# A change to a kernel

A Trainium2 kernel in Tile for eight cores. Each change is traced through the code before it is run; then its result is given, and at the end why.

## The inputs

From the reference program:

~~~python
kernel_name = 'mk_flamingo_gated_d2_seqx_r4_9aa6df'
~~~

The reference program's inputs, by name, type and shape, before any split over the cores:

~~~text
x: bfloat16 [8, 256, 512]
ctx_512: bfloat16 [8, 256, 128]
g_xattn: bfloat16 [2]
g_ffn: bfloat16 [2]
L0_ffn_router_w: bfloat16 [512, 8]
L0_ffn_router_b: bfloat16 [8]
L0_ffn_expert_w: bfloat16 [8, 512, 512]
L0_ffn_expert_b: bfloat16 [8, 512]
L0_ffn_out_w: bfloat16 [512, 512]
L0_ffn_out_b: bfloat16 [512]
L1_xattn_Wq: bfloat16 [512, 512]
L1_xattn_Wkv_expand: bfloat16 [1024, 128]
L1_xattn_Wout: bfloat16 [512, 512]
L1_ffn_w_gate_up: bfloat16 [4096, 512]
L1_ffn_w_down: bfloat16 [512, 2048]
~~~

## The kernel

This version passes the check below.

~~~python
import contextlib
import concourse.bass as bass
import concourse.tile as tile
from concourse import mybir
from concourse.masks import make_identity
BF = mybir.dt.bfloat16
F32 = mybir.dt.float32
I32 = mybir.dt.int32
AF = mybir.ActivationFunctionType
ALU = mybir.AluOpType
AX = mybir.AxisListType
ET = mybir.EngineType
EPS = 1e-5
LIMIT = 70.0
SC0 = 0.25
SC1 = 1.0 / (32.0 ** 0.5)
def input_shard_spec():
    ax = ("core_a", "core_b", "hbm")
    return {"x": (ax, None, None), "ctx_512": (ax, None, None)}
def kernel(tc, ins, outs):
    nc = tc.nc
    out = outs[0]
    es = contextlib.ExitStack()
    with es:
        const = es.enter_context(tc.sbuf_pool(name="const", bufs=1))
        wts = es.enter_context(tc.sbuf_pool(name="wts", bufs=1))
        act = es.enter_context(tc.sbuf_pool(name="act", bufs=1))
        work = es.enter_context(tc.sbuf_pool(name="work", bufs=3))
        psS = es.enter_context(tc.psum_pool(name="psS", bufs=2))
        psM = es.enter_context(tc.psum_pool(name="psM", bufs=2))
        psT = es.enter_context(tc.psum_pool(name="psT", bufs=1))
        cur = [0]
        def bank(name, shape, dt=F32):
            return psT.tile(shape, dt, name=name, tag=f"T{cur[0]}")
        x_sb = act.tile([128, 2, 512], BF, name="x_sb")
        ctx_sb = act.tile([128, 2, 128], BF, name="ctx_sb")
        gts = const.tile([128, 4], BF, name="gts")
        nc.sync.dma_start(out=x_sb[:, 0, :], in_=ins["x"][0, 0:128, :])
        nc.scalar.dma_start(out=ctx_sb[:], in_=ins["ctx_512"][0].rearrange("(t p) c -> p t c", p=128))
        nc.sync.dma_start(out=x_sb[:, 1, :], in_=ins["x"][0, 128:256, :])
        nc.scalar.dma_start(out=gts[:, 0:2], in_=ins["g_xattn"][:].partition_broadcast(128))
        nc.sync.dma_start(out=gts[:, 2:4], in_=ins["g_ffn"][:].partition_broadcast(128))
        ctxT = act.tile([128, 1, 256], BF, name="ctxT")
        nc.sync.dma_start_transpose(out=ctxT[:], in_=ins["ctx_512"][0])
        wkvT = wts.tile([128, 1, 1024], BF, name="wkvT")
        nc.sync.dma_start_transpose(out=wkvT[:], in_=ins["L1_xattn_Wkv_expand"][:, :])
        eb_raw = wts.tile([32, 128], BF, name="eb_raw")
        nc.sync.dma_start(out=eb_raw[:], in_=ins["L0_ffn_expert_b"][:, :].rearrange("e (m p) -> (e m) p", p=128))
        rw = wts.tile([128, 4, 8], BF, name="rw")
        nc.sync.dma_start(out=rw[:], in_=ins["L0_ffn_router_w"][:, :].rearrange("(k p) e -> p k e", p=128))
        rb = wts.tile([1, 8], BF, name="rb")
        nc.sync.dma_start(out=rb[:], in_=ins["L0_ffn_router_b"][:].unsqueeze(0))
        ob = wts.tile([1, 512], BF, name="ob")
        nc.sync.dma_start(out=ob[:], in_=ins["L0_ffn_out_b"][:].unsqueeze(0))
        ew = [wts.tile([128, 4, 512], BF, name=f"ew{e}") for e in range(8)]
        for e in range(8):
            nc.sync.dma_start(out=ew[e][:], in_=ins["L0_ffn_expert_w"][e].rearrange("(k p) d -> p k d", p=128))
        ow = wts.tile([128, 4, 512], BF, name="ow")
        nc.sync.dma_start(out=ow[:], in_=ins["L0_ffn_out_w"][:, :].rearrange("(k p) d -> p k d", p=128))
        wqT = wts.tile([128, 4, 512], BF, name="wqT")
        nc.sync.dma_start_transpose(out=wqT[:], in_=ins["L1_xattn_Wq"][:, :])
        woT = wts.tile([128, 4, 512], BF, name="woT")
        nc.sync.dma_start_transpose(out=woT[:], in_=ins["L1_xattn_Wout"][:, :])
        guT = [wts.tile([128, 4, 1024], BF, name=f"guT{c}") for c in range(4)]
        wdT = [wts.tile([128, 8, 512], BF, name=f"wdT{c}") for c in range(2)]
        for c in (0, 2, 1, 3):
            nc.sync.dma_start_transpose(out=guT[c][:], in_=ins["L1_ffn_w_gate_up"][c * 1024:(c + 1) * 1024, :])
        for c in range(2):
            nc.sync.dma_start_transpose(out=wdT[c][:], in_=ins["L1_ffn_w_down"][:, c * 1024:(c + 1) * 1024])
        es.enter_context(tc.manual_schedule(engines={ET.PE, ET.Activation}))
        sched = contextlib.ExitStack()
        es.enter_context(sched)
        sched.enter_context(tc.manual_schedule(engines={ET.DVE, ET.Pool}))
        mhalf = const.tile([128, 1], F32, name="mhalf")
        nc.gpsimd.memset(mhalf[:], -0.5)
        ident = const.tile([128, 128], BF, name="ident")
        make_identity(nc, ident[:])
        ones1 = const.tile([1, 128], BF, name="ones1")
        nc.gpsimd.memset(ones1[:], 1.0)
        V0 = act.tile([128, 2, 8, 32], BF, name="V0")
        nc.gpsimd.memset(V0[:].rearrange("p a b c -> p (a b c)").bitcast(F32), 0.0)
        nc.gpsimd.memset(V0[:, :, :, 16:17], 1.0)
        V1 = act.tile([128, 2, 16, 33], BF, name="V1")
        nc.gpsimd.memset(V1[:, :, :, 32:33], 1.0)
        wz = const.tile([128, 512], BF, name="wz")
        nc.vector.memset(wz[:].bitcast(F32), 0.0)
        kpad = act.tile([128, 2, 2, 4, 32], BF, name="kpad")
        nc.vector.memset(kpad[:].rearrange("p a b c d -> p (a b c d)").bitcast(F32), 0.0)
        qpad = [act.tile([128, 2, 4, 4, 32], BF, name=f"qpad{t}") for t in range(2)]
        for t in range(2):
            nc.vector.memset(qpad[t][:].rearrange("p a b c d -> p (a b c d)").bitcast(F32), 0.0)
        gt32 = const.tile([128, 4], F32, name="gt32")
        tg_x = [gt32[:, 0:1], gt32[:, 1:2]]
        tg_f = [gt32[:, 2:3], gt32[:, 3:4]]
        tg_fh = const.tile([128, 1], F32, name="tg_fh")
        junk = const.tile([128, 1], F32, name="junk")
        nc.scalar.activation(out=junk[:], in_=mhalf[:], func=AF.Exp)
        warm = psS.tile([128, 512], F32, name="warm", tag="S")
        for i in range(8):
            nc.tensor.matmul(warm[:], lhsT=wz[:, 0:128], rhs=wz[:], start=True, stop=True)
        def rsqrt_var(mv, exact):
            rs = work.tile([128, 1], F32, name="rs", tag="rs")
            nc.vector.tensor_scalar(out=rs[:], in0=mv[:, 1:2], scalar1=EPS, scalar2=None, op0=ALU.add)
            if exact:
                nc.scalar.activation(out=rs[:], in_=rs[:], func=AF.Sqrt)
                nc.vector.reciprocal(out=rs[:], in_=rs[:])
            else:
                nc.gpsimd.tensor_tensor(out=rs[:], in0=rs[:], in1=mhalf[:], op=ALU.pow)
            return rs
        def aggr(st):
            mv = work.tile([128, 2], F32, name="mv", tag="mv")
            nc.vector.bn_aggr(out=mv[:], in_=st)
            return mv
        stat = [act.tile([128, 2], BF, name=f"stat{t}") for t in range(2)]
        statk = act.tile([128, 2, 2], BF, name="statk")
        KT = act.tile([128, 2, 256], BF, name="KT")
        QT = [act.tile([128, 2, 4, 128], BF, name=f"QT{t}") for t in range(2)]
        def q0_norm(t, mv, rs):
            xv = x_sb[:, t, :].rearrange("p (h r j d) -> p h j r d", h=2, r=4, j=4)
            for h in range(2):
                nc.vector.tensor_scalar(out=qpad[t][:, h, :, :, 0:16], in0=xv[:, h], scalar1=mv[:, 0:1], scalar2=rs[:],
                                        op0=ALU.subtract, op1=ALU.mult)
        def q0_T(t, h, eng):
            pq = bank("pq", [128, 4, 128], BF)
            for j in range(4):
                nc.tensor.transpose(pq[:, j, :], qpad[t][:, h, j].rearrange("p r d -> p (r d)"), ident[:])
            if eng == "act":
                nc.scalar.copy(out=QT[t][:, h], in_=pq[:])
            else:
                nc.vector.tensor_copy(out=QT[t][:, h], in_=pq[:])
        def sqmax(outcol, src, n, w):
            sq = work.tile([128, w], BF, name="sq", tag="sq")
            nc.vector.tensor_tensor(out=sq[:], in0=src, in1=src, op=ALU.mult)
            ssum = work.tile([128, n], F32, name="ssum", tag="ssum")
            nc.vector.tensor_reduce(out=ssum[:], in_=sq[:].rearrange("p (n d) -> p n d", n=n), axis=AX.X, op=ALU.add)
            nc.vector.tensor_reduce(out=outcol, in_=ssum[:], axis=AX.X, op=ALU.max)
        def stat_q0(t):
            qs = work.tile([128, 512], BF, name="qs", tag="qs", bufs=2)
            nc.gpsimd.tensor_copy(out=qs[:].rearrange("p (a d) -> p a d", d=16), in_=qpad[t][:].rearrange("p h j r d -> p (h j r) d")[:, :, 0:16])
            return qs
        def scores0(t, h, rp, kt, exact=None):
            s2 = psS.tile([128, 2, 4, 128], F32, name="s2", tag="S")
            for ri in range(2):
                r = rp * 2 + ri
                nc.tensor.matmul(s2[:, ri].rearrange("p j q -> p (j q)"), lhsT=KT[32 * r:32 * r + 32, h, kt * 128:(kt + 1) * 128],
                                 rhs=QT[t][32 * r:32 * r + 32, h].rearrange("p j q -> p (j q)"), start=True, stop=exact is None,
                                 tile_position=(32 * r, 0))
            if exact is not None:
                sel, negmT = exact
                for j in range(4):
                    for ri in range(2):
                        r = rp * 2 + ri
                        nc.tensor.matmul(s2[:, ri, j, :], lhsT=sel[32 * r:32 * r + 32, h * 4 + j, :],
                                         rhs=negmT[32 * r:32 * r + 32, :], start=False, stop=(j == 3), tile_position=(32 * r, 0))
            p = work.tile([128, 2, 4, 128], BF, name="p", tag="P", bufs=8)
            nc.scalar.activation(out=p[:], in_=s2[:], func=AF.Exp, scale=SC0)
            return p
        def av0(po, P, h):
            for kt in range(2):
                for r in range(4):
                    nc.tensor.matmul(po[32 * r:32 * r + 32, :], lhsT=V0[:, kt, h * 4 + r, :], rhs=P[r // 2][kt][:, r % 2].rearrange("p j q -> p (j q)"),
                                     start=(kt == 0), stop=(kt == 1), tile_position=(0, 32 * r))
        def po0():
            return psM.tile([128, 512], F32, name="po", tag="M")
        def normalize0(po, t, h, dst, st=None):
            oT = work.tile([128, 512], BF, name="oT", tag="oT", bufs=2)
            nc.vector.tensor_copy(out=oT[:], in_=po[:])
            pT = bank("pT", [128, 4, 4, 32], BF)
            for j in range(4):
                nc.tensor.transpose(pT[:, j].rearrange("p r d -> p (r d)"), oT[:, j * 128:(j + 1) * 128], ident[:])
            rc = work.tile([128, 4, 4], F32, name="rc", tag="rc")
            nc.vector.reciprocal(out=rc[:], in_=pT[:, :, :, 16])
            on = work.tile([128, 4, 4, 16], F32, name="on", tag="on", bufs=2)
            nc.vector.tensor_tensor(out=on[:].rearrange("p r j d -> p j r d"), in0=pT[:, :, :, 0:16],
                                    in1=rc[:].unsqueeze(3).to_broadcast([128, 4, 4, 16]), op=ALU.mult)
            nc.vector.tensor_tensor(out=dst[:, h * 256:(h + 1) * 256], in0=on[:].rearrange("p a b c -> p (a b c)"),
                                    in1=x_sb[:, t, h * 256:(h + 1) * 256], op=ALU.add)
            if st is not None:
                nc.vector.bn_stats(out=st[:, h, :], in_=dst[:, h * 256:(h + 1) * 256])
        def ln_a(src, st=None, exact=False):
            if st is None:
                st = work.tile([128, 6], F32, name="st", tag="st")
                nc.vector.bn_stats(out=st[:], in_=src)
                st = st[:]
            mv = aggr(st)
            return mv, rsqrt_var(mv, exact)
        def ln_b(src, ms):
            xn = work.tile([128, 512], BF, name="xn", tag="xn", bufs=2)
            nc.vector.tensor_scalar(out=xn[:], in0=src, scalar1=ms[0][:, 0:1], scalar2=ms[1][:], op0=ALU.subtract, op1=ALU.mult)
            return xn
        def ln_c(xn, xT):
            px = bank("px", [128, 4, 128], BF)
            for k in range(4):
                nc.tensor.transpose(px[:, k, :], xn[:, k * 128:(k + 1) * 128], ident[:])
            nc.vector.tensor_copy(out=xT[:], in_=px[:])
        eb = wts.tile([128, 32], F32, name="eb")
        def router_a(xT):
            lg = bank("lg", [128, 8])
            for k in range(4):
                nc.tensor.matmul(lg[:], lhsT=xT[:, k, :], rhs=rw[:, k, :], start=(k == 0), stop=False)
            nc.tensor.matmul(lg[:], lhsT=ones1[:], rhs=rb[:], start=False, stop=True)
            ls = work.tile([128, 8], F32, name="ls", tag="ls")
            nc.vector.tensor_copy(out=ls[:], in_=lg[:])
            mx = work.tile([128, 8], F32, name="mx", tag="mx")
            nc.vector.max(out=mx[:], in_=ls[:])
            dd = work.tile([128, 1], F32, name="dd", tag="dd")
            nc.vector.tensor_tensor(out=dd[:], in0=mx[:, 0:1], in1=mx[:, 1:2], op=ALU.subtract)
            return ls, mx, dd
        def router_b(R):
            nc.scalar.activation(out=R[2][:], in_=R[2][:], func=AF.Tanh, scale=0.5)
        def router_c(R):
            ls, mx, th = R
            c = work.tile([128, 1], F32, name="gc", tag="gc")
            nc.vector.tensor_scalar(out=c[:], in0=th[:], scalar1=-0.5, scalar2=0.5, op0=ALU.mult, op1=ALU.add)
            g1 = work.tile([128, 8], F32, name="g1", tag="g1")
            nc.vector.tensor_scalar(out=g1[:], in0=ls[:], scalar1=mx[:, 0:1], scalar2=th[:], op0=ALU.is_ge, op1=ALU.mult)
            g2 = work.tile([128, 8], F32, name="g2", tag="g2")
            nc.vector.tensor_scalar(out=g2[:], in0=ls[:], scalar1=mx[:, 1:2], scalar2=c[:], op0=ALU.is_ge, op1=ALU.mult)
            gb = work.tile([128, 8], BF, name="gb", tag="gb")
            nc.vector.tensor_tensor(out=gb[:], in0=g1[:], in1=g2[:], op=ALU.add)
            return gb
        def router_d(gb, Gb, eh):
            pg = bank("pg", [128, 4, 128])
            for e in range(4):
                nc.tensor.matmul(pg[:, e, :], lhsT=gb[:, eh * 4 + e:eh * 4 + e + 1].to_broadcast([128, 128]), rhs=ident[:], start=True, stop=True)
            nc.vector.tensor_copy(out=Gb[:, eh * 4:eh * 4 + 4, :], in_=pg[:])
        def exp_mm(e, xT, pool=None, tag="M"):
            ph = (psM if pool is None else pool).tile([128, 4, 128], F32, name="ph", tag=tag)
            for m in range(4):
                for k in range(4):
                    nc.tensor.matmul(ph[:, m, :], lhsT=ew[e][:, k, m * 128:(m + 1) * 128], rhs=xT[:, k, :], start=(k == 0), stop=(k == 3))
            return ph
        def exp_act(e, ph):
            h = work.tile([128, 4, 128], BF, name="h", tag="h", bufs=4)
            for m in range(4):
                nc.scalar.activation(out=h[:, m, :], in_=ph[:, m, :], func=AF.Gelu_apprx_tanh, bias=eb[:, e * 4 + m:e * 4 + m + 1])
            return h
        def exp_acc(e, h, Gb, acc, pool=None):
            gbc = Gb[:, e, :].unsqueeze(1).to_broadcast([128, 4, 128])
            eng, dst, first = (nc.gpsimd, pool, e == 1) if pool is not None and e in (1, 3, 5) else (nc.vector, acc, e == 0)
            if first:
                eng.tensor_tensor(out=dst[:], in0=h[:], in1=gbc, op=ALU.mult)
            else:
                eng.tensor_tensor(out=h[:], in0=h[:], in1=gbc, op=ALU.mult)
                eng.tensor_tensor(out=dst[:], in0=dst[:], in1=h[:], op=ALU.add)
            if pool is not None and e == 6:
                nc.vector.tensor_tensor(out=acc[:], in0=acc[:], in1=pool[:], op=ALU.add)
        def moe_mm(acc):
            po2 = bank("po2", [128, 512])
            for c in range(2):
                cs = slice(c * 256, (c + 1) * 256)
                nc.tensor.matmul(po2[:, cs], lhsT=ones1[:], rhs=ob[:, cs], start=True, stop=False)
                for m in range(4):
                    nc.tensor.matmul(po2[:, cs], lhsT=acc[:, m, :], rhs=ow[:, m, cs], start=False, stop=(m == 3))
            return po2
        def resid(po, scalar, src, dst):
            st = work.tile([128, 2, 6], F32, name="st2", tag="st2", bufs=4)
            for c in range(2):
                cs = slice(c * 256, (c + 1) * 256)
                nc.vector.scalar_tensor_tensor(out=dst[:, cs], in0=po[:, cs], scalar=scalar, in1=src[:, cs], op0=ALU.mult, op1=ALU.add)
                r = nc.vector.bn_stats(out=st[:, c, :], in_=dst[:, cs])
            return st, r.ins
        def moe_out(acc, x1t, dst):
            return resid(moe_mm(acc), tg_f[0], x1t, dst)[0]
        K1T = act.tile([128, 4, 256], BF, name="K1T")
        bones = const.tile([128, 4], BF, name="bones")
        def colmax(outcol, src):
            sq = work.tile([128, 4, 128], BF, name="sq1", tag="sq")
            nc.vector.tensor_tensor(out=sq[:], in0=src, in1=src, op=ALU.mult)
            pn = bank("pn", [128, 4, 4])
            for m in range(4):
                nc.tensor.matmul(pn[:, m, :], lhsT=sq[:, m, :], rhs=bones[:], start=True, stop=True)
            nc.vector.tensor_reduce(out=outcol, in_=pn[:], axis=AX.XY, op=ALU.max)
        def prep_k1(mp):
            pk1 = bank("pk1", [128, 2, 256])
            for mi in range(2):
                m = mp * 2 + mi
                nc.tensor.matmul(pk1[:, mi, :], lhsT=wkvT[:, 0, m * 128:(m + 1) * 128], rhs=ctxT[:, 0, :], start=True, stop=True)
            nc.vector.tensor_copy(out=K1T[:, mp * 2:mp * 2 + 2, :], in_=pk1[:])
        def prep_v1(t):
            pv = bank("pv", [128, 512])
            nc.tensor.matmul(pv[:], lhsT=ctxT[:, 0, t * 128:(t + 1) * 128], rhs=wkvT[:, 0, 512:1024], start=True, stop=True)
            nc.vector.tensor_copy(out=V1[:, t, :, 0:32], in_=pv[:].rearrange("p (h d) -> p h d", h=16))
        def q1(xT, Q1T):
            pq1 = bank("pq1", [128, 4, 128])
            for m in range(4):
                for k in range(4):
                    nc.tensor.matmul(pq1[:, m, :], lhsT=wqT[:, k, m * 128:(m + 1) * 128], rhs=xT[:, k, :], start=(k == 0), stop=(k == 3))
            nc.vector.tensor_copy(out=Q1T[:], in_=pq1[:])
        def s1_mm(t, Q1T, rp, kt, exact=None):
            s2 = psS.tile([128, 2, 4, 128], F32, name="s2b", tag="S")
            if kt == t:
                for ri in range(2):
                    nc.tensor.matmul(s2[:, ri], lhsT=ident[:], rhs=maskT[:].unsqueeze(1).to_broadcast([128, 4, 128]), start=True, stop=False)
            for m in range(4):
                for ri in range(2):
                    r = rp * 2 + ri
                    nc.tensor.matmul(s2[:, ri, m, :], lhsT=K1T[32 * r:32 * r + 32, m, kt * 128:(kt + 1) * 128],
                                     rhs=Q1T[32 * r:32 * r + 32, m, :], start=(kt != t), stop=exact is None and (kt != t or m == 3), tile_position=(32 * r, 0))
                    if exact is not None:
                        sel, negmT = exact
                        nc.tensor.matmul(s2[:, ri, m, :], lhsT=sel[32 * r:32 * r + 32, m, :],
                                         rhs=negmT[32 * r:32 * r + 32, :], start=False, stop=(kt != t or m == 3), tile_position=(32 * r, 0))
            return s2
        def s1_exp(s2):
            p = work.tile([128, 2, 4, 128], BF, name="p1", tag="P", bufs=8)
            nc.scalar.activation(out=p[:], in_=s2[:], func=AF.Exp, scale=SC1)
            return p
        def av1(t, P, rp, ri, po):
            r = rp * 2 + ri
            for m in range(4):
                for kt in range(t + 1):
                    nc.tensor.matmul(po[:, ri, m, :], lhsT=P[kt][:, ri, m, :], rhs=V1[:, kt, m * 4 + r, :], start=(kt == 0), stop=(kt == t))
        def norm1(po, rp, o_sb):
            ov = o_sb[:].rearrange("p (m r) d -> p r m d", r=4)
            rc = work.tile([128, 2, 4], F32, name="rc1", tag="rc1")
            nc.vector.reciprocal(out=rc[:], in_=po[:, :, :, 32])
            nc.vector.tensor_tensor(out=ov[:, rp * 2:rp * 2 + 2], in0=po[:, :, :, 0:32], in1=rc[:].unsqueeze(3).to_broadcast([128, 2, 4, 32]), op=ALU.mult)
        def o1_T(o_sb):
            px = bank("pxo", [128, 4, 128], BF)
            of = o_sb[:].rearrange("p h d -> p (h d)")
            for k in range(4):
                nc.tensor.transpose(px[:, k, :], of[:, k * 128:(k + 1) * 128], ident[:])
            O1T = work.tile([128, 4, 128], BF, name="O1T", tag="O1T", bufs=2)
            nc.vector.tensor_copy(out=O1T[:], in_=px[:])
            return O1T
        def o1_out(O1T, x2t, dst):
            po3 = bank("po3", [128, 512])
            for c in range(2):
                cs = slice(c * 256, (c + 1) * 256)
                for k in range(4):
                    nc.tensor.matmul(po3[:, cs], lhsT=O1T[:, k, :], rhs=woT[:, k, cs], start=(k == 0), stop=(k == 3))
            return resid(po3, tg_x[1], x2t, dst)
        def ffn_up(ip, xT):
            c, o = ip // 4, (ip % 4) * 256
            pgu = psM.tile([128, 2, 2, 128], F32, name="pgu", tag="M")
            for u in range(2):
                for i in range(2):
                    for k in range(4):
                        nc.tensor.matmul(pgu[:, u, i, :], lhsT=guT[u * 2 + c][:, k, o + i * 128:o + (i + 1) * 128], rhs=xT[:, k, :],
                                         start=(k == 0), stop=(k == 3))
            return pgu
        def ffn_h(ip, pgu, hT):
            th = work.tile([128, 2, 128], BF, name="th", tag="th")
            nc.scalar.activation(out=th[:], in_=pgu[:, 0], func=AF.Tanh, scale=0.5)
            sg = work.tile([128, 2, 128], BF, name="sg", tag="sg")
            nc.vector.scalar_tensor_tensor(out=sg[:], in0=th[:], scalar=1.0, in1=pgu[:, 0], op0=ALU.add, op1=ALU.mult)
            nc.vector.tensor_tensor(out=hT[:, ip * 2:ip * 2 + 2, :], in0=pgu[:, 1], in1=sg[:], op=ALU.mult)
        def ffn_down(ip, hT, pd):
            for it in (ip * 2, ip * 2 + 1):
                nc.tensor.matmul(pd[:], lhsT=hT[:, it, :], rhs=wdT[it // 8][:, it % 8, :], start=(it == 0), stop=(it == 15))
        def ffn_fin(pd, x3t, dst):
            nc.vector.scalar_tensor_tensor(out=dst, in0=pd[:], scalar=tg_fh[:], in1=x3t, op0=ALU.mult, op1=ALU.add)
        def unsafe():
            mx = work.tile([1, 8], F32, name="fmx", tag="fmx")
            for g, cols in enumerate(([stat[0][:, 0:1], stat[0][:, 1:2], stat[1][:, 0:1], stat[1][:, 1:2]],
                                      [statk[:, 0, 0:1], statk[:, 1, 0:1], statk[:, 0, 1:2], statk[:, 1, 1:2]])):
                pf = bank("pf", [1, 4, 128])
                for c in range(4):
                    nc.tensor.matmul(pf[:, c, :], lhsT=cols[c], rhs=ident[:], start=True, stop=True)
                nc.vector.tensor_reduce(out=mx[:, g * 4:g * 4 + 4], in_=pf[:], axis=AX.X, op=ALU.max)
            km = work.tile([1, 4], F32, name="fkm", tag="fkm")
            nc.vector.tensor_tensor(out=km[:].rearrange("p (a b) -> p a b", a=2), in0=mx[:].rearrange("p (a s b) -> p a s b", a=2, s=2)[:, :, 0],
                                    in1=mx[:].rearrange("p (a s b) -> p a s b", a=2, s=2)[:, :, 1], op=ALU.max)
            nc.vector.tensor_tensor(out=km[:, 0:2], in0=km[:, 0:2], in1=km[:, 2:4], op=ALU.mult)
            ov = work.tile([1, 2], F32, name="fov", tag="fov")
            for i, sc in enumerate((SC0, SC1)):
                nc.vector.tensor_scalar(out=ov[:, i:i + 1], in0=km[:, i:i + 1], scalar1=(LIMIT / sc) ** 2, scalar2=None, op0=ALU.is_gt)
            fl = act.tile([1, 1], I32, name="fl")
            nc.vector.tensor_tensor(out=fl[:], in0=ov[:, 0:1], in1=ov[:, 1:2], op=ALU.max)
            return fl
        maskT = const.tile([128, 128], BF, name="maskT")
        maskb = const.tile([128, 256], BF, name="maskb")
        def exact_path(t, dst, ep):
            sel = ep.tile([128, 8, 128], BF, name=f"sel{t}", tag="sel")
            selid = ep.tile([128, 8], F32, name=f"selid{t}", tag="selid")
            nc.vector.tensor_reduce(out=selid[:], in_=ident[:].rearrange("p (r c) -> p c r", r=4)[:, 0:8, :], axis=AX.X, op=ALU.add)
            nc.vector.tensor_copy(out=sel[:], in_=selid[:].unsqueeze(2).to_broadcast([128, 8, 128]))
            negm = ep.tile([128, 2, 4, 32], BF, name=f"negm{t}", tag="negm")
            nc.vector.memset(negm[:], 0.0)
            negmT = ep.tile([128, 2, 128], BF, name=f"negmT{t}", tag="negmT")
            for h in range(2):
                for jp in range(2):
                    for rp in range(2):
                        s1 = psS.tile([128, 2, 2, 256], F32, name="s1", tag="S")
                        for jj in range(2):
                            for ri in range(2):
                                r = rp * 2 + ri
                                nc.tensor.matmul(s1[:, ri, jj, :], lhsT=QT[t][32 * r:32 * r + 32, h, jp * 2 + jj, :],
                                                 rhs=KT[32 * r:32 * r + 32, h, :], start=True, stop=True, tile_position=(32 * r, 0))
                        nc.vector.tensor_reduce(out=negm[:, 0, rp * 2:rp * 2 + 2, h * 4 + jp * 2:h * 4 + jp * 2 + 2], in_=s1[:],
                                                axis=AX.X, op=ALU.max, negate=True)
            pm = bank("pm", [128, 128], BF)
            nc.tensor.transpose(pm[:], negm[:, 0].rearrange("p r d -> p (r d)"), ident[:])
            nc.vector.tensor_copy(out=negmT[:, 0, :], in_=pm[:])
            ex = (sel, negmT[:, 0, :])
            for h in range(2):
                po = po0()
                av0(po, [[scores0(t, h, rp, kt, ex) for kt in range(2)] for rp in range(2)], h)
                normalize0(po, t, h, x1[t][:])
            xT = work.tile([128, 4, 128], BF, name="xTe", tag="xT", bufs=3)
            ln_c(ln_b(x1[t][:], ln_a(x1[t][:], exact=True)), xT)
            R = router_a(xT)
            router_b(R)
            gb = router_c(R)
            Gb = work.tile([128, 8, 128], BF, name="Gbe", tag="Gb", bufs=2)
            acc = work.tile([128, 4, 128], BF, name="acce", tag="acc", bufs=2)
            for eh in range(2):
                router_d(gb, Gb, eh)
            for e in range(8):
                exp_acc(e, exp_act(e, exp_mm(e, xT)), Gb, acc)
            moe_out(acc, x1[t][:], x2[t][:])
            xT = work.tile([128, 4, 128], BF, name="xTe", tag="xT", bufs=3)
            ln_c(ln_b(x2[t][:], ln_a(x2[t][:], exact=True)), xT)
            Q1T = work.tile([128, 4, 128], BF, name="Q1Te", tag="Q1T", bufs=2)
            q1(xT, Q1T)
            nk = 128 * (t + 1)
            nmb = 512 // nk
            for mg in range(4 // nmb):
                for rp in range(2):
                    s1 = psS.tile([128, 2, nmb, nk], F32, name="s1b", tag="S")
                    for ri in range(2):
                        nc.tensor.matmul(s1[:, ri], lhsT=ident[:],
                                         rhs=maskb[:, 256 - nk:256].unsqueeze(1).to_broadcast([128, nmb, nk]), start=True, stop=False)
                    for mi in range(nmb):
                        m = mg * nmb + mi
                        for ri in range(2):
                            r = rp * 2 + ri
                            nc.tensor.matmul(s1[:, ri, mi, :], lhsT=Q1T[32 * r:32 * r + 32, m, :],
                                             rhs=K1T[32 * r:32 * r + 32, m, 0:nk], start=False, stop=(mi == nmb - 1), tile_position=(32 * r, 0))
                    nc.vector.tensor_reduce(out=negm[:, 1, rp * 2:rp * 2 + 2, mg * nmb:(mg + 1) * nmb], in_=s1[:], axis=AX.X, op=ALU.max, negate=True)
            pm = bank("pm1", [128, 128], BF)
            nc.tensor.transpose(pm[:], negm[:, 1].rearrange("p r d -> p (r d)"), ident[:])
            nc.vector.tensor_copy(out=negmT[:, 1, :], in_=pm[:])
            ex = (sel, negmT[:, 1, :])
            o_sb = work.tile([128, 16, 32], BF, name="o_sbe", tag="o_sb", bufs=2)
            for rp in range(2):
                P = [s1_exp(s1_mm(t, Q1T, rp, kt, ex)) for kt in range(t + 1)]
                po = bank("po1", [128, 2, 4, 33])
                for ri in range(2):
                    av1(t, P, rp, ri, po)
                norm1(po, rp, o_sb)
            o1_out(o1_T(o_sb), x2[t][:], x3[t][:])
            xT = work.tile([128, 4, 128], BF, name="xTe", tag="xT", bufs=3)
            ln_c(ln_b(x3[t][:], ln_a(x3[t][:], exact=True)), xT)
            hT = work.tile([128, 16, 128], BF, name="hTe", tag="hT", bufs=2)
            for ip in range(8):
                ffn_h(ip, ffn_up(ip, xT), hT)
            pd = bank("pd", [128, 512])
            for ip in range(8):
                ffn_down(ip, hT, pd)
            ffn_fin(pd, x3[t][:], dst)
        x1 = [act.tile([128, 512], F32, name=f"x1_{t}") for t in range(2)]
        x2 = [act.tile([128, 512], F32, name=f"x2_{t}") for t in range(2)]
        x3 = [act.tile([128, 512], F32, name=f"x3_{t}") for t in range(2)]
        mine = [act.tile([128, 512], BF, name=f"mine{t}") for t in range(2)]
        lowp = es.enter_context(nc.allow_low_precision(reason="0/1 selector, bound check"))
        def nt(nm, shape, dt=BF, tag=None, bufs=2):
            return work.tile(shape, dt, name=nm, tag=tag, bufs=bufs)
        st0 = [work.tile([128, 6], F32, name="st", tag="st") for t in range(2)]
        nc.vector.bn_stats(out=st0[0][:], in_=x_sb[:, 0, :])
        mv0 = aggr(st0[0][:])
        rs0 = rsqrt_var(mv0, False)
        nc.vector.bn_stats(out=st0[1][:], in_=x_sb[:, 1, :])
        for t in range(2):
            nc.vector.tensor_copy(out=kpad[:, t, :, :, 0:16], in_=ctx_sb[:, t, :].rearrange("p (h r d) -> p h r d", h=2, r=4))
        pk = bank("pk", [128, 2, 2, 128], BF)
        for t in range(2):
            for h in range(2):
                nc.tensor.transpose(pk[:, h, t, :], kpad[:, t, h].rearrange("p r d -> p (r d)"), ident[:])
        nc.scalar.activation(out=gt32[:], in_=gts[:], func=AF.Tanh)
        nc.scalar.copy(out=KT[:].rearrange("p h (t k) -> p h t k", t=2), in_=pk[:])
        q0_norm(0, mv0, rs0)
        q0_T(0, 0, "dve")
        mv1 = aggr(st0[1][:])
        rs1 = rsqrt_var(mv1, False)
        q0_T(0, 1, "dve")
        for t in range(2):
            nc.vector.tensor_scalar(out=V0[:, t, :, 0:16], in0=ctx_sb[:, t, :].rearrange("p (g d) -> p g d", g=8), scalar1=tg_x[0], scalar2=None, op0=ALU.mult)
        q0_norm(1, mv1, rs1)
        sched.close()
        nc.gpsimd.memset(maskT[:], 0.0)
        nc.gpsimd.affine_select(out=maskT[:], in_=maskT[:], compare_op=ALU.is_ge, fill=-1e30, base=0, pattern=[[1, 128]], channel_multiplier=-1)
        nc.gpsimd.memset(maskb[:], 0.0)
        nc.gpsimd.affine_select(out=maskb[:, 128:256], in_=maskb[:, 128:256], compare_op=ALU.is_ge, fill=-1e30,
                                base=0, pattern=[[-1, 128]], channel_multiplier=1)
        qs = [stat_q0(t) for t in range(2)]
        st1 = [nt("st1", [128, 2, 6], F32, "st1") for t in range(2)]
        xT1 = [nt("xT1", [128, 4, 128], BF, "xT", 3) for t in range(2)]
        Gb = [nt("Gb", [128, 8, 128], BF, "Gb") for t in range(2)]
        acc = [nt("acc", [128, 4, 128], BF, "acc") for t in range(2)]
        accP = [nt("accP", [128, 4, 128], BF, "accP") for t in range(2)]
        xT2 = [nt("xT2", [128, 4, 128], BF, "xT", 3) for t in range(2)]
        Q1T = [nt("Q1T", [128, 4, 128], BF, "Q1T") for t in range(2)]
        o_sb = [nt("o_sb", [128, 16, 32], BF, "o_sb") for t in range(2)]
        xT3 = [nt("xT3", [128, 4, 128], BF, "xT", 3) for t in range(2)]
        hT = [nt("hT", [128, 16, 128], BF, "hT") for t in range(2)]
        def l0(t):
            for h in range(2):
                po = po0()
                for rp in range(2):
                    av0(po, [scores0(t, h, rp, kt) for kt in range(2)], rp, h)
                normalize0(po, t, h, x1[t][:], st1[t])
        def ln(src, xT, st=None):
            ln_c(ln_b(src, ln_a(src, st)), xT)
        def router(t):
            R = router_a(xT1[t])
            router_b(R)
            gb = router_c(R)
            router_d(gb, Gb[t], 0)
            router_d(gb, Gb[t], 1)
        def experts(t, es_):
            for e in es_:
                exp_acc(e, exp_act(e, exp_mm(e, xT1[t])), Gb[t], acc[t])
        def on(t):
            cur[0] = t
        pairs = [(t, h, rp) for t in range(2) for h in range(2) for rp in range(2)]
        PO, PP = {}, {}
        def av_half(b, kt):
            t, h = b // 2, b % 2
            if kt == 0:
                PO[b] = po0()
            for r in range(4):
                nc.tensor.matmul(PO[b][32 * r:32 * r + 32, :], lhsT=V0[:, kt, h * 4 + r, :], rhs=PP[b][r // 2][kt][:, r % 2].rearrange("p j q -> p (j q)"),
                                 start=(kt == 0), stop=(kt == 1), tile_position=(0, 32 * r))
        def fin0(b):
            t, h = b // 2, b % 2
            on(t)
            normalize0(PO[b], t, h, x1[t][:], st1[t])
        for b in range(4):
            t, h = b // 2, b % 2
            PP[b] = [[None, None], [None, None]]
            for i in range(4):
                PP[b][i // 2][i % 2] = scores0(t, h, i // 2, i % 2)
                if b == 0:
                    on(1)
                    if i < 2:
                        q0_T(1, i, "dve")
                    elif i == 2:
                        peb = bank("peb", [128, 32], BF)
                        nc.tensor.transpose(peb[:], eb_raw[:], ident[0:32, 0:32])
                        nc.vector.tensor_copy(out=eb[:], in_=peb[:])
                elif i == 1 or i == 2:
                    av_half(b - 1, i - 1)
                elif i == 3:
                    fin0(b - 1)
                on(0)
                if b == 3 and i == 2:
                    ln(x1[0][:], xT1[0], st1[0][:])
        ph = {}
        R = router_a(xT1[0])
        ph[0, 0] = exp_mm(0, xT1[0], psS, "S")
        router_b(R)
        gb = router_c(R)
        av_half(3, 0)
        av_half(3, 1)
        ph[0, 1] = exp_mm(1, xT1[0], psS, "S")
        fin0(3)
        on(0)
        router_d(gb, Gb[0], 0)
        router_d(gb, Gb[0], 1)
        ph[0, 2] = exp_mm(2, xT1[0])
        on(1)
        ln_c_args = (x1[1][:], xT1[1], st1[1][:])
        for e in range(8):
            if e > 2:
                ph[0, e] = exp_mm(e, xT1[0])
            if e == 3:
                ln(*ln_c_args)
            elif e == 5:
                R = router_a(xT1[1])
            exp_acc(e, exp_act(e, ph[0, e]), Gb[0], acc[0], accP[0])
            if e == 6:
                router_b(R)
                gb = router_c(R)
                router_d(gb, Gb[1], 0)
                router_d(gb, Gb[1], 1)
        S = []
        for e in range(3):
            ph[1, e] = exp_mm(e, xT1[1], *((psS, "S") if e < 2 else ()))
        for e in range(8):
            if e > 2:
                ph[1, e] = exp_mm(e, xT1[1])
            if e == 0:
                on(0)
                st2 = moe_out(acc[0], x1[0][:], x2[0][:])
                ms = ln_a(None, st2[:])
                on(1)
                prep_k1(0)
            elif e == 1:
                xn = ln_b(x2[0][:], ms)
                on(1)
                prep_k1(1)
            elif e == 2:
                prep_v1(0)
            elif e == 3:
                on(1)
                prep_v1(1)
            elif e == 5:
                on(0)
                ln_c(xn, xT2[0])
            elif e == 6:
                q1(xT2[0], Q1T[0])
            elif e == 7:
                S = [s1_mm(0, Q1T[0], rp, 0) for rp in range(2)]
            exp_acc(e, exp_act(e, ph[1, e]), Gb[1], acc[1], accP[1])
        def av_mm(t, rp, P):
            po1 = bank("po1", [128, 2, 4, 33])
            for ri in range(2):
                av1(t, P, rp, ri, po1)
            return po1
        def busy(n):
            w = psM.tile([128, 512], F32, name="w", tag="M")
            for _ in range(n):
                nc.tensor.matmul(w[:], lhsT=wz[:, 0:128], rhs=wz[:], start=True, stop=True)
        sched.enter_context(tc.manual_schedule(engines={ET.DVE, ET.Pool}))
        P0 = [[s1_exp(S[rp])] for rp in range(2)]
        busy(3)
        on(1)
        po2 = moe_mm(acc[1])
        on(0)
        pa = av_mm(0, 0, P0[0])
        busy(1)
        pb = psM.tile([128, 2, 4, 33], F32, name="po1m", tag="M")
        for ri in range(2):
            av1(0, P0[1], 1, ri, pb)
        st2 = resid(po2, tg_f[0], x1[1][:], x2[1][:])[0]
        norm1(pa, 0, o_sb[0])
        norm1(pb, 1, o_sb[0])
        ms = ln_a(None, st2[:])
        busy(2)
        O1T = o1_T(o_sb[0])
        busy(2)
        xn = ln_b(x2[1][:], ms)
        st2 = o1_out(O1T, x2[0][:], x3[0][:])[0]
        ms = ln_a(None, st2[:])
        on(1)
        ln_c(xn, xT2[1])
        q1(xT2[1], Q1T[1])
        on(0)
        xn = ln_b(x3[0][:], ms)
        ln_c(xn, xT3[0])
        busy(2)
        sched.close()
        SB = [s1_mm(1, Q1T[1], 0, kt) for kt in range(2)]
        P1 = [[s1_exp(SB[0]), s1_exp(SB[1])], [None, None]]
        def ffn(t, hook):
            pd = None
            for ip in range(8):
                pgu = ffn_up(ip, xT3[t])
                ffn_h(ip, pgu, hT[t])
                hook(ip)
                on(t)
                if ip >= 2:
                    if pd is None:
                        pd = bank("pd", [128, 512])
                    ffn_down(ip - 2, hT[t], pd)
            ffn_down(6, hT[t], pd)
            ffn_down(7, hT[t], pd)
            ffn_fin(pd, x3[t][:], mine[t][:])
        def hook0(ip):
            on(1)
            if ip == 0:
                P1[1][0] = s1_exp(s1_mm(1, Q1T[1], 1, 0))
                norm1(av_mm(1, 0, P1[0]), 0, o_sb[1])
            elif ip == 1:
                P1[1][1] = s1_exp(s1_mm(1, Q1T[1], 1, 1))
            elif ip == 2:
                norm1(av_mm(1, 1, P1[1]), 1, o_sb[1])
                st["O"] = o1_T(o_sb[1])
            elif ip == 3:
                st["st"], st["late"] = o1_out(st["O"], x2[1][:], x3[1][:])
                st["ms"] = ln_a(None, st["st"][:])
            elif ip == 5:
                ln_c(ln_b(x3[1][:], st["ms"]), xT3[1])
                with tc.issue_after(st["late"]):
                    nc.vector.tensor_scalar(out=tg_fh[:], in0=tg_f[1], scalar1=0.5, scalar2=None, op0=ALU.mult)
        def hook1(ip):
            on(0)
            if ip == 0:
                with tc.issue_after(st["late"]):
                    nc.vector.tensor_reduce(out=bones[:], in_=ident[:].rearrange("p (r c) -> p r c", r=4), axis=AX.X, op=ALU.add)
                    for t in range(2):
                        sqmax(stat[t][:, 0:1], qs[t][:], 32, 512)
                        sqmax(statk[:, 0, t:t + 1], ctx_sb[:, t, :], 8, 128)
            elif ip < 3:
                t = ip - 1
                with tc.issue_after(st["late"]):
                    colmax(stat[t][:, 1:2], Q1T[t][:])
                    colmax(statk[:, 1, t:t + 1], K1T[:, :, t * 128:(t + 1) * 128])
            elif ip == 3:
                st["fl"] = unsafe()
        st = {}
        ffn(0, hook0)
        ffn(1, hook1)
        v = nc.values_load(st["fl"][0:1, 0:1], engines=(ET.PE, ET.Activation, ET.DVE), min_val=0, max_val=1,
                           skip_runtime_bounds_check_because="0/1 compare result")
        with tc.If(v != 0, preferred_fallthrough_block=False):
            with tc.sbuf_pool(name="ex", bufs=1) as ep:
                for t in range(2):
                    exact_path(t, mine[t][:], ep)
        gat = es.enter_context(tc.sbuf_pool(name="gat", bufs=1))
        every = [gat.tile([128, 8, 512], BF, name=f"every{t}") for t in range(2)]
        with tc.collective(replica_groups=[list(range(8))], shared_outs=[e[:] for e in every], sems=2) as cc:
            for t in range(2):
                inc = cc.remote_dma_broadcast_einops(every[t][:], mine[t][:], remote_sem=cc.sems[t], repeat="R p f -> S p R f")
                cc.wait_inc(cc.sems[t], inc, acquire=[every[t][:]])
        for t in range(2):
            nc.sync.dma_start(out=out[:, :, :].rearrange("r (t p) f -> t p r f", t=2)[t], in_=every[t][:])
~~~

## The check

Each version is built for the chip and then run in the instruction-level simulator with its race detector on. The run must end, and the outputs must be finite and agree with the reference within bounds. A version can fail by a data race, a semaphore race, a deadlock, NaN or inf, wrong values, a read of memory that it has not written, or a refusal by the build. The simulator fills memory that was never written with NaN and refuses most reads of bytes that still belong to an earlier tile. Tile gives a tile its slot at its first write; tiles of one tag take their slots in the order in which the code first writes them, while other ready work may be reordered; a deadlock over slots is found when the kernel is built. The race detector takes semaphore waits and drains, with what follows from them, as order. Queue order serves between TensorE's matmuls and transposes, except in the row-tile case below; on another engine it does not order a compute instruction's write after an earlier compute instruction's read, whatever the distance. It also counts as data races, when nothing orders them, two engines on one PSUM bank and 32-partition quadrant, reads included; two matmuls from different row tiles of one tiling mode into one bank and quadrant; and two Pool instructions in which different Q7 cores both read or both write the same 16 partitions, the cores being counted from each operand's start partition. A wait on an engine's compute instruction covers its earlier compute instructions. Most reads of SBUF or PSUM bytes last written under another tensor's name are refused, padding included.

## Change 1, to the kernel above

~~~diff
--- before.py
+++ after.py
@@ -264,19 +264,20 @@
             return resid(moe_mm(acc), tg_f[0], x1t, dst)[0]
         K1T = act.tile([128, 4, 256], BF, name="K1T")
         bones = const.tile([128, 4], BF, name="bones")
-        def colmax(outcol, src):
-            sq = work.tile([128, 4, 128], BF, name="sq1", tag="sq")
+        def col_a(src):
+            sq = work.tile([128, 4, 128], BF, name="sq1", tag="h", bufs=4)
             nc.vector.tensor_tensor(out=sq[:], in0=src, in1=src, op=ALU.mult)
+            return sq
+        def col_b(sq, outcol):
             pn = bank("pn", [128, 4, 4])
             for m in range(4):
                 nc.tensor.matmul(pn[:, m, :], lhsT=sq[:, m, :], rhs=bones[:], start=True, stop=True)
             nc.vector.tensor_reduce(out=outcol, in_=pn[:], axis=AX.XY, op=ALU.max)
-        def prep_k1(mp):
-            pk1 = bank("pk1", [128, 2, 256])
-            for mi in range(2):
-                m = mp * 2 + mi
-                nc.tensor.matmul(pk1[:, mi, :], lhsT=wkvT[:, 0, m * 128:(m + 1) * 128], rhs=ctxT[:, 0, :], start=True, stop=True)
-            nc.vector.tensor_copy(out=K1T[:, mp * 2:mp * 2 + 2, :], in_=pk1[:])
+        def prep_k1(t):
+            pk1 = bank("pk1", [128, 4, 128])
+            for m in range(4):
+                nc.tensor.matmul(pk1[:, m, :], lhsT=wkvT[:, 0, m * 128:(m + 1) * 128], rhs=ctxT[:, 0, t * 128:(t + 1) * 128], start=True, stop=True)
+            nc.vector.tensor_copy(out=K1T[:, :, t * 128:(t + 1) * 128], in_=pk1[:])
         def prep_v1(t):
             pv = bank("pv", [128, 512])
             nc.tensor.matmul(pv[:], lhsT=ctxT[:, 0, t * 128:(t + 1) * 128], rhs=wkvT[:, 0, 512:1024], start=True, stop=True)
@@ -351,14 +352,16 @@
                 nc.tensor.matmul(pd[:], lhsT=hT[:, it, :], rhs=wdT[it // 8][:, it % 8, :], start=(it == 0), stop=(it == 15))
         def ffn_fin(pd, x3t, dst):
             nc.vector.scalar_tensor_tensor(out=dst, in0=pd[:], scalar=tg_fh[:], in1=x3t, op0=ALU.mult, op1=ALU.add)
+        def flag_a(g):
+            cols = ([stat[0][:, 0:1], stat[0][:, 1:2], stat[1][:, 0:1], stat[1][:, 1:2]],
+                    [statk[:, 0, 0:1], statk[:, 1, 0:1], statk[:, 0, 1:2], statk[:, 1, 1:2]])[g]
+            pf = bank("pf", [1, 4, 128])
+            for c in range(4):
+                nc.tensor.matmul(pf[:, c, :], lhsT=cols[c], rhs=ident[:], start=True, stop=True)
+            nc.vector.tensor_reduce(out=fmx[:, g * 4:g * 4 + 4], in_=pf[:], axis=AX.X, op=ALU.max)
+        fmx = const.tile([1, 8], F32, name="fmx")
         def unsafe():
-            mx = work.tile([1, 8], F32, name="fmx", tag="fmx")
-            for g, cols in enumerate(([stat[0][:, 0:1], stat[0][:, 1:2], stat[1][:, 0:1], stat[1][:, 1:2]],
-                                      [statk[:, 0, 0:1], statk[:, 1, 0:1], statk[:, 0, 1:2], statk[:, 1, 1:2]])):
-                pf = bank("pf", [1, 4, 128])
-                for c in range(4):
-                    nc.tensor.matmul(pf[:, c, :], lhsT=cols[c], rhs=ident[:], start=True, stop=True)
-                nc.vector.tensor_reduce(out=mx[:, g * 4:g * 4 + 4], in_=pf[:], axis=AX.X, op=ALU.max)
+            mx = fmx
             km = work.tile([1, 4], F32, name="fkm", tag="fkm")
             nc.vector.tensor_tensor(out=km[:].rearrange("p (a b) -> p a b", a=2), in0=mx[:].rearrange("p (a s b) -> p a s b", a=2, s=2)[:, :, 0],
                                     in1=mx[:].rearrange("p (a s b) -> p a s b", a=2, s=2)[:, :, 1], op=ALU.max)
@@ -459,12 +462,14 @@
             return work.tile(shape, dt, name=nm, tag=tag, bufs=bufs)
         st0 = [work.tile([128, 6], F32, name="st", tag="st") for t in range(2)]
         nc.vector.bn_stats(out=st0[0][:], in_=x_sb[:, 0, :])
+        for t in range(2):
+            nc.vector.tensor_copy(out=kpad[:, t, :, :, 0:16], in_=ctx_sb[:, t, :].rearrange("p (h r d) -> p h r d", h=2, r=4))
         mv0 = aggr(st0[0][:])
         rs0 = rsqrt_var(mv0, False)
         nc.vector.bn_stats(out=st0[1][:], in_=x_sb[:, 1, :])
-        for t in range(2):
-            nc.vector.tensor_copy(out=kpad[:, t, :, :, 0:16], in_=ctx_sb[:, t, :].rearrange("p (h r d) -> p h r d", h=2, r=4))
+        cur[0] = 1
         pk = bank("pk", [128, 2, 2, 128], BF)
+        cur[0] = 0
         for t in range(2):
             for h in range(2):
                 nc.tensor.transpose(pk[:, h, t, :], kpad[:, t, h].rearrange("p r d -> p (r d)"), ident[:])
@@ -534,20 +539,25 @@
                 PP[b][i // 2][i % 2] = scores0(t, h, i // 2, i % 2)
                 if b == 0:
                     on(1)
-                    if i < 2:
-                        q0_T(1, i, "dve")
-                    elif i == 2:
-                        peb = bank("peb", [128, 32], BF)
-                        nc.tensor.transpose(peb[:], eb_raw[:], ident[0:32, 0:32])
-                        nc.vector.tensor_copy(out=eb[:], in_=peb[:])
+                    if i >= 2:
+                        q0_T(1, i - 2, "dve")
                 elif i == 1 or i == 2:
                     av_half(b - 1, i - 1)
-                elif i == 3:
+                elif i == 3 and b > 1:
                     fin0(b - 1)
+                if b == 2 and i == 0:
+                    fin0(0)
                 on(0)
                 if b == 3 and i == 2:
                     ln(x1[0][:], xT1[0], st1[0][:])
+                if b == 1 and i == 3:
+                    on(1)
+                    prep_k1(0)
+                    peb = bank("peb", [128, 32], BF)
+                    nc.tensor.transpose(peb[:], eb_raw[:], ident[0:32, 0:32])
+                    nc.vector.tensor_copy(out=eb[:], in_=peb[:])
         ph = {}
+        on(0)
         R = router_a(xT1[0])
         ph[0, 0] = exp_mm(0, xT1[0], psS, "S")
         router_b(R)
@@ -558,52 +568,48 @@
         fin0(3)
         on(0)
         router_d(gb, Gb[0], 0)
+        ph[0, 2] = exp_mm(2, xT1[0])
+        on(0)
         router_d(gb, Gb[0], 1)
-        ph[0, 2] = exp_mm(2, xT1[0])
-        on(1)
-        ln_c_args = (x1[1][:], xT1[1], st1[1][:])
+        ms1 = ln_a(None, st1[1][:])
         for e in range(8):
             if e > 2:
                 ph[0, e] = exp_mm(e, xT1[0])
-            if e == 3:
-                ln(*ln_c_args)
+            exp_acc(e, exp_act(e, ph[0, e]), Gb[0], acc[0], accP[0])
+            if e == 2:
+                xn1 = ln_b(x1[1][:], ms1)
             elif e == 5:
+                on(1)
+                ln_c(xn1, xT1[1])
+            elif e == 6:
                 R = router_a(xT1[1])
-            exp_acc(e, exp_act(e, ph[0, e]), Gb[0], acc[0], accP[0])
-            if e == 6:
-                router_b(R)
-                gb = router_c(R)
+        router_b(R)
+        gb = router_c(R)
+        S, hh = [], {}
+        for e in range(8):
+            ph[1, e] = exp_mm(e, xT1[1], *((psS, "S") if e < 2 else ()))
+            if e == 1:
+                on(0)
+                po2 = moe_mm(acc[0])
+                on(1)
                 router_d(gb, Gb[1], 0)
+                st2 = resid(po2, tg_f[0], x1[0][:], x2[0][:])[0]
+                ms = ln_a(None, st2[:])
+            elif e == 2:
+                on(1)
                 router_d(gb, Gb[1], 1)
-        S = []
-        for e in range(3):
-            ph[1, e] = exp_mm(e, xT1[1], *((psS, "S") if e < 2 else ()))
-        for e in range(8):
-            if e > 2:
-                ph[1, e] = exp_mm(e, xT1[1])
-            if e == 0:
-                on(0)
-                st2 = moe_out(acc[0], x1[0][:], x2[0][:])
-                ms = ln_a(None, st2[:])
-                on(1)
-                prep_k1(0)
-            elif e == 1:
                 xn = ln_b(x2[0][:], ms)
-                on(1)
-                prep_k1(1)
-            elif e == 2:
-                prep_v1(0)
-            elif e == 3:
-                on(1)
-                prep_v1(1)
-            elif e == 5:
+            elif e == 4:
                 on(0)
                 ln_c(xn, xT2[0])
-            elif e == 6:
+            elif e == 5:
                 q1(xT2[0], Q1T[0])
             elif e == 7:
                 S = [s1_mm(0, Q1T[0], rp, 0) for rp in range(2)]
-            exp_acc(e, exp_act(e, ph[1, e]), Gb[1], acc[1], accP[1])
+            hh[e] = exp_act(e, ph[1, e])
+            if e > 0:
+                for f in ((0, 1) if e == 1 else (e,)):
+                    exp_acc(f, hh[f], Gb[1], acc[1], accP[1])
         def av_mm(t, rp, P):
             po1 = bank("po1", [128, 2, 4, 33])
             for ri in range(2):
@@ -615,35 +621,38 @@
                 nc.tensor.matmul(w[:], lhsT=wz[:, 0:128], rhs=wz[:], start=True, stop=True)
         sched.enter_context(tc.manual_schedule(engines={ET.DVE, ET.Pool}))
         P0 = [[s1_exp(S[rp])] for rp in range(2)]
-        busy(3)
         on(1)
+        prep_v1(0)
+        busy(2)
         po2 = moe_mm(acc[1])
         on(0)
         pa = av_mm(0, 0, P0[0])
+        norm1(pa, 0, o_sb[0])
         busy(1)
         pb = psM.tile([128, 2, 4, 33], F32, name="po1m", tag="M")
         for ri in range(2):
             av1(0, P0[1], 1, ri, pb)
+        norm1(pb, 1, o_sb[0])
+        busy(1)
+        on(0)
+        O1T = o1_T(o_sb[0])
         st2 = resid(po2, tg_f[0], x1[1][:], x2[1][:])[0]
-        norm1(pa, 0, o_sb[0])
-        norm1(pb, 1, o_sb[0])
         ms = ln_a(None, st2[:])
-        busy(2)
-        O1T = o1_T(o_sb[0])
-        busy(2)
+        st2 = o1_out(O1T, x2[0][:], x3[0][:])[0]
         xn = ln_b(x2[1][:], ms)
-        st2 = o1_out(O1T, x2[0][:], x3[0][:])[0]
         ms = ln_a(None, st2[:])
         on(1)
+        prep_v1(1)
         ln_c(xn, xT2[1])
+        prep_k1(1)
+        on(0)
+        xn = ln_b(x3[0][:], ms)
+        on(1)
         q1(xT2[1], Q1T[1])
         on(0)
-        xn = ln_b(x3[0][:], ms)
         ln_c(xn, xT3[0])
-        busy(2)
         sched.close()
-        SB = [s1_mm(1, Q1T[1], 0, kt) for kt in range(2)]
-        P1 = [[s1_exp(SB[0]), s1_exp(SB[1])], [None, None]]
+        P1 = [[None, None], [None, None]]
         def ffn(t, hook):
             pd = None
             for ip in range(8):
@@ -655,24 +664,27 @@
                     if pd is None:
                         pd = bank("pd", [128, 512])
                     ffn_down(ip - 2, hT[t], pd)
+            if t == 0:
+                on(1)
+                ln_c(st["xn"], xT3[1])
             ffn_down(6, hT[t], pd)
             ffn_down(7, hT[t], pd)
             ffn_fin(pd, x3[t][:], mine[t][:])
         def hook0(ip):
             on(1)
             if ip == 0:
-                P1[1][0] = s1_exp(s1_mm(1, Q1T[1], 1, 0))
+                P1[0] = [s1_exp(s1_mm(1, Q1T[1], 0, kt)) for kt in range(2)]
+            elif ip == 2:
+                P1[1] = [s1_exp(s1_mm(1, Q1T[1], 1, kt)) for kt in range(2)]
                 norm1(av_mm(1, 0, P1[0]), 0, o_sb[1])
-            elif ip == 1:
-                P1[1][1] = s1_exp(s1_mm(1, Q1T[1], 1, 1))
-            elif ip == 2:
+            elif ip == 4:
                 norm1(av_mm(1, 1, P1[1]), 1, o_sb[1])
+            elif ip == 5:
                 st["O"] = o1_T(o_sb[1])
-            elif ip == 3:
+            elif ip == 6:
                 st["st"], st["late"] = o1_out(st["O"], x2[1][:], x3[1][:])
                 st["ms"] = ln_a(None, st["st"][:])
-            elif ip == 5:
-                ln_c(ln_b(x3[1][:], st["ms"]), xT3[1])
+                st["xn"] = ln_b(x3[1][:], st["ms"])
                 with tc.issue_after(st["late"]):
                     nc.vector.tensor_scalar(out=tg_fh[:], in0=tg_f[1], scalar1=0.5, scalar2=None, op0=ALU.mult)
         def hook1(ip):
@@ -681,14 +693,17 @@
                 with tc.issue_after(st["late"]):
                     nc.vector.tensor_reduce(out=bones[:], in_=ident[:].rearrange("p (r c) -> p r c", r=4), axis=AX.X, op=ALU.add)
                     for t in range(2):
+                        st["q", t] = col_a(Q1T[t][:])
+                        st["k", t] = col_a(K1T[:, :, t * 128:(t + 1) * 128])
                         sqmax(stat[t][:, 0:1], qs[t][:], 32, 512)
                         sqmax(statk[:, 0, t:t + 1], ctx_sb[:, t, :], 8, 128)
-            elif ip < 3:
-                t = ip - 1
-                with tc.issue_after(st["late"]):
-                    colmax(stat[t][:, 1:2], Q1T[t][:])
-                    colmax(statk[:, 1, t:t + 1], K1T[:, :, t * 128:(t + 1) * 128])
-            elif ip == 3:
+            elif 3 <= ip < 5:
+                col_b(st["q", ip - 3], stat[ip - 3][:, 1:2])
+            elif 5 <= ip < 7:
+                col_b(st["k", ip - 5], statk[:, 1, ip - 5:ip - 4])
+                flag_a(0) if ip == 6 else None
+            elif ip == 7:
+                flag_a(1)
                 st["fl"] = unsafe()
         st = {}
         ffn(0, hook0)
~~~

### Trace

1. Hunks in order.
 - `colmax` splits into `col_a` (a square in tag "h", bufs=4, on DVE) and `col_b` (`pn` in a T bank).
 - `prep_k1(t)` now covers one key half for all four m.
 - `unsafe` splits into `flag_a(g)` plus a const tile `fmx` [1,8].
 - The `kpad` copies move up, and `pk` goes to tag T1.
 - In the b loop, `q0_T(1,·)` moves to i=2,3, `fin0(0)` moves to b=2 i=0, and `prep_k1(0)` and `peb` move to b=1 i=3.
 - In the expert loops, the t=1 layernorm is spread out, `router_b/c` come after the loop, and `moe_mm(acc[0])` and `router_d` move to e=1 and e=2. `exp_acc` for e=0 is delayed by one trip.
 - The manual section gains `prep_v1(0)`, `prep_v1(1)` and `prep_k1(1)`, and is reordered.
 - `hook0` and `hook1` are re-timed, and `ln_c` for `xT3[1]` comes after the ffn(0) loop.

2. Do names and shapes hold? `sq` [128,4,128] BF equals `h` in shape and dtype. `fmx` is bound after `def flag_a` but before any call, so the closure resolves. `col_b(st["q", ip - 3], stat[ip - 3][:, 1:2])` passes its arguments in the defined order. `pk1` [128,4,128] F32 is 2048 bytes, one bank. Its four matmuls each use `start=True` on disjoint columns and nothing accumulates, so the cleared written-bits do no harm.

3. The start. `pk` takes T1 and is read by the ACT copy into `KT`. `pq` for (0,0) and (0,1) take T0. The next T1 tile is `pq` of `q0_T(1,0)` at b=0 i=2, which waits on that ACT copy; ACT issues it before any Exp of the scores. DVE order is bn_stats, two kpad copies, aggr, add, bn_stats, then q0_norm. The kpad copies depend only on the ctx DMA and the memset. No cycle.

4. The b loop by hand.
 - b=0: scores at i=0..3, `q0_T(1,0)` at i=2, `q0_T(1,1)` at i=3. `QT[1]` is first read at b=2, so both halves are written.
 - b=1: `av_half(0,0)` and `av_half(0,1)` at i=1,2. At i=3 neither `fin0` condition holds; `on(1)`, `pk1` and `peb` go through T1 in turn.
 - b=2: i=0 gives `fin0(0)` with pT on T0, then PO[1] takes the second M slot, and i=3 gives `fin0(1)`.
 - b=3: PO[2] needs PO[0]'s slot, freed by the `oT` copy at b=2. At i=2 `ln(x1[0]...)` reads both halves of x1[0], written by `fin0(0)` and `fin0(1)`. i=3 gives `fin0(2)`.
 
 Every block finishes once, `fin0(3)` after the loop.

5. Could the eight "P" slots jam with the later `fin0`? `fin0` reads PO, not P. The ninth P (b=2 i=0) needs PP[0][0][0], whose reader is `av_half(0,0)` at b=1. P tiles of b=3 need PP[1], read at b=2 i=1 and i=2. The (rp=0, kt=1) tile at b=3 i=1 follows `av_half(1,1)` on the PE queue. Closed.

6. Is `eb` ready for the first Gelu? `peb` is copied by DVE in code before `exp_act(0, ...)`, which is only reached after the b loop; Tile orders the read after that write.

7. First expert loop. M slots run PO[2], PO[3], ph[0,2], ph[0,3]; `ph[0,2]` waits on the `fin0(2)` copy and `ph[0,3]` on the `fin0(3)` copy, neither of which needs a later PE instruction. `xn1` at e=2 uses `ms1` from `st1[1]`, filled by `fin0(2)` and `fin0(3)`. At e=5 `ln_c` takes T1, and at e=6 `lg` takes T1 after the px copy. `dd` is passed through Tanh after all eight Gelus; nothing needs it before that.

8. Second loop, the suspect being Gb[1] arriving late while h has four slots. ACT runs `exp_act(1,0)` and `(1,1)`. PE at e=1 runs `ph[1,1]`, `moe_mm(acc[0])` on T0 and `router_d(gb, Gb[1], 0)` on T1. `moe_mm` waits for acc[0], whose last input is h(0,7), issued on ACT before `router_b`. `gb` needs that Tanh, also already issued. So Gb[1] columns 0..3 are produced without any h slot of t=1. At e=1 the loop runs f=0,1: DVE writes acc first, Pool writes accP first. At e=2 `router_d(...,1)` precedes `exp_acc(4)` in code, so columns 4..7 are written before their read. At e=6 acc takes accP after e=1,3,5. No circular wait, and each expert is added once.

9. Layer-1 reads for t=0. `s1_mm(0, Q1T[0], rp, 0)` reads `K1T[..., m, 0:128]` for all m; `prep_k1(0)` wrote `K1T[:, :, 0:128]`. The two S tiles take the slots of ph[1,0] and ph[1,1], read by ACT at e=0 and e=1. `av_mm(0,...)` reads only `V1[:, 0]`: columns 0..31 from `prep_v1(0)`, column 32 from the Pool memset.

10. The manual section pins PE, ACT, DVE and Pool, so orders must be compatible. PE: pv, w, po2, pa, w, pb, w, px(o1), po3, pv1, px, pk1, pq1, px(T0). DVE: pv copy, norm1(pa), norm1(pb), O1T copy, resid(po2), stats, resid(po3), ln_b, stats, pv1 copy, px, pk1, ln_b(x3), Q1T copy, px(T0).
 - T1: po2 waits for the pv copy, pv1 for resid(po2).
 - T0: px(o1) waits for norm1(pa), po3 for the O1T copy, the last px for resid(po3).
 - M: the w tiles are never read, and pb is read at norm1(pb).
 
 Each DVE item needs a PE item that needs only earlier DVE items. `ln_b(x2[1], ms)` takes the first `ms`, before it is rebound to x3[0]'s statistics; `ln_b(x3[0], ms)` takes the second. Values hold.

11. "xT" with three slots is first written as xT1[0], xT1[1], xT2[0], xT2[1], xT3[0], xT3[1]. The fourth needs the t=0 experts done, the fifth `q1` of t=0, the sixth ph[1,7]. All are earlier on PE. "xn" with two slots: the fifth needs the third's transposes, done at e=4.

12. ffn(0). At ip=0 two S tiles follow the P0 exps. `K1T[...,128:256]` and `V1[:,1]` exist from step 10. At ip=2 two more S tiles reuse slots after `P1[0]`'s exps, and each bank holds a single row tile r between releases, so no row-tile clash. T1 then carries po1, po1, pxo, po3, px, while T0 holds `pd`. `tg_fh` is written at ip=6, before `ffn_fin`. `st["xn"]` depends on po3, earlier on PE.

13. ffn(1). `pd` is on T1 after the xT3[1] copy. pn and pf use T0, freed by `ffn_fin` of t=0. Four squares fill the four "h" slots, all freed since the experts. col_b runs at ip=3,4 for q and ip=5,6 for k. `flag_a(0)` at ip=6 reads stat columns 0 (ip=0) and 1 (ip=3,4). `flag_a(1)` at ip=7 reads statk entries written at ip=0, 5 and 6. `fmx` 0..3 and 4..7 are both written before `km`.

14. Are DVE and PE kept off one PSUM bank? Tile's page says its bank tracker serializes same-bank pairs of two engines, and live tiles never share a bank. The Trainium skill's PSUM page asks for exactly that guard by bank × quadrant. Total banks: S 4, M 2, T 2, which is 8.

15. Weighing: no fault followed to an end. The riskiest new access is `exp_acc(0)` on Gb[1] after the delayed router; it is closed by `router_d(gb, Gb[1], 0)` standing before it with no t=1 h slot required. The forecast is that the version passes.

Verdict before the run: it passes the check (chance of passing: 88 in 100).

### Result

The version passed the check.

## Why change 1 passed

A near version read memory that it had not written, or went out of bounds:

~~~text
concourse.bass_interp.WorkerFailure: Worker process crashed during simulation: 1 (exit code 1), 2 (exit code 1), 3 (exit code 1), 4 (exit code 1), 5 (exit code 1), 6 (exit code 1), 7 (exit code 1), 8 (exit code 1)
Worker 1 raised RuntimeError: Attempt to read data for sbuf tensor Gb_287 (id: 77) accessed memory that's uninitialized
(The other workers' errors are in this exception's `raised`, and on stderr.)
~~~

From that version to this one:

~~~diff
--- before.py
+++ after.py
@@ -586,5 +586,5 @@
         router_b(R)
         gb = router_c(R)
-        S = []
+        S, hh = [], {}
         for e in range(8):
             ph[1, e] = exp_mm(e, xT1[1], *((psS, "S") if e < 2 else ()))
@@ -607,5 +607,8 @@
             elif e == 7:
                 S = [s1_mm(0, Q1T[0], rp, 0) for rp in range(2)]
-            exp_acc(e, exp_act(e, ph[1, e]), Gb[1], acc[1], accP[1])
+            hh[e] = exp_act(e, ph[1, e])
+            if e > 0:
+                for f in ((0, 1) if e == 1 else (e,)):
+                    exp_acc(f, hh[f], Gb[1], acc[1], accP[1])
         def av_mm(t, rp, P):
             po1 = bank("po1", [128, 2, 4, 33])
~~~

The place most easily broken is the gate tile `Gb[1]` at the start of the second expert loop. Its writers, `router_d(gb, Gb[1], 0)` and `router_d(gb, Gb[1], 1)`, now stand inside that loop, at e=1 and e=2, while `exp_acc` reads `Gb[:, e, :]`.

In the near version the loop ended with `exp_acc(e, exp_act(e, ph[1, e]), Gb[1], acc[1], accP[1])` on every trip. At e=0 it read column 0 of `Gb[1]` before any line had written it. Tile can order a read only after writes already traced. The message names `Gb_287` as uninitialized; it is `Gb[1]` at e=0, since the two versions differ only in when these products are traced, only the product at e=0 precedes its column's write, and the version that holds it back passes.

In this version `hh[e] = exp_act(e, ph[1, e])` keeps the activation and `if e > 0:` holds back the product. At e=1, `router_d` first writes columns 0 to 3, then `for f in ((0, 1) if e == 1 else (e,))` handles experts 0 and 1. Columns 4 to 7 are written at e=2; column 4 is first read at e=4. Each expert is added once.

The deciding rule, that a product's read of a tile needs an earlier write in code order, comes from the code and the message.

The trace in hindsight. The forecast was right. Step 8 decided it: it places `router_d(gb, Gb[1], 0)` before the reads of f=0,1 and the second half before expert 4.

Step 12 is false in "each bank holds a single row tile r between releases": for t=1, kt=1 the branch `if kt == t` first sends a 128-row `ident` matmul into each of the two banks, and only then the 32-row tile r. Each bank therefore takes two kinds of matmul, though only one 32-row tile. The pass settles for the checker that this raises no conflict; on a chip it is not run.

To carry over. When the writer of a tile moves into a loop that also reads it, go through the first trips in code order and check that each column's write is traced before its first read.
